# A change to a kernel

A Trainium2 kernel in raw Bass for eight cores. Each change is traced through the code before it is run; then its result is given, and at the end why.

## The inputs

From the reference program:

~~~python
kernel_name = 'mk_audio_tower_d2_tok_audfeat512_r4_4fab04'
~~~

The reference program's inputs, by name, type and shape, before any split over the cores:

~~~text
x: float32 [4, 750, 128]
L0_tok_W_z: float32 [128, 128, 2]
L0_tok_b_z: float32 [128]
L0_tok_W_f: float32 [128, 128, 2]
L0_tok_b_f: float32 [128]
L0_tok_W_o: float32 [128, 128, 2]
L0_tok_b_o: float32 [128]
L0_attn_Wqk: float32 [128, 256]
L0_attn_bqk: float32 [256]
L0_attn_Wv: float32 [128, 128]
L0_attn_bv: float32 [128]
L0_attn_Wo: float32 [128, 128]
L0_attn_bo: float32 [128]
L0_attn_rotations: float32 [8, 4, 16]
L0_ffn_router_w: float32 [128, 4]
L0_ffn_router_b: float32 [4]
L0_ffn_enc_w1: float32 [4, 128, 256]
L0_ffn_enc_b1: float32 [4, 256]
L0_ffn_enc_w2: float32 [4, 256, 256]
L0_ffn_enc_b2: float32 [4, 256]
L0_ffn_enc_g: float32 [4, 256]
L0_ffn_enc_beta: float32 [4, 256]
L0_ffn_attn_in_w: float32 [4, 256, 768]
L0_ffn_attn_in_b: float32 [4, 768]
L0_ffn_attn_out_w: float32 [4, 256, 256]
L0_ffn_attn_out_b: float32 [4, 256]
L0_ffn_lstm_wi_f: float32 [4, 256, 1024]
L0_ffn_lstm_wh_f: float32 [4, 256, 1024]
L0_ffn_lstm_b_f: float32 [4, 1024]
L0_ffn_lstm_wi_b: float32 [4, 256, 1024]
L0_ffn_lstm_wh_b: float32 [4, 256, 1024]
L0_ffn_lstm_b_b: float32 [4, 1024]
L0_ffn_sig_w1: float32 [4, 512, 256]
L0_ffn_sig_b1: float32 [4, 256]
L0_ffn_sig_w2: float32 [4, 256, 256]
L0_ffn_sig_b2: float32 [4, 256]
L0_ffn_tan_w1: float32 [4, 512, 256]
L0_ffn_tan_b1: float32 [4, 256]
L0_ffn_tan_w2: float32 [4, 256, 256]
L0_ffn_tan_b2: float32 [4, 256]
L0_ffn_dec_w1: float32 [4, 256, 256]
L0_ffn_dec_b1: float32 [4, 256]
L0_ffn_dec_w2: float32 [4, 256, 128]
L0_ffn_dec_b2: float32 [4, 128]
L0_ffn_dec_g: float32 [4, 128]
L0_ffn_dec_beta: float32 [4, 128]
L1_attn_W_Q: float32 [128, 128]
L1_attn_W_K: float32 [128, 128]
L1_attn_W_V: float32 [128, 128]
L1_ffn_pos_w: float32 [128, 1, 3]
L1_ffn_pos_b: float32 [128]
L1_ffn_qkv_w: float32 [384, 128]
L1_ffn_qkv_b: float32 [384]
L1_ffn_wo_w: float32 [128, 128]
L1_ffn_wo_b: float32 [128]
~~~

## The kernel

This version passes the check below. Parts that the changes do not touch are left out, as marked.

~~~python
from contextlib import ExitStack
import concourse.bass as bass
from concourse import mybir
ALU = mybir.AluOpType
ACT = mybir.ActivationFunctionType
F32 = mybir.dt.float32
F16 = mybir.dt.float16
BF16 = mybir.dt.bfloat16
AX = mybir.AxisListType.X
P = 128
B, T, E = 1, 749, 4
D_EXPERT = 2 * P
BANK = 512
HD = 16
# ... lines 15 to 24 left out
QUAD = 4
TILES = -(-T // P)
Q_TILES = -(-TH // P)
Q_START = [min(P * t, TH - P) for t in range(Q_TILES)]
K_SIZE = [min(P, T - P * t) for t in range(TILES)]
HALF = 3 * P
Q_PARTS = (0, 0, 0, 1, 1, 2)
K_PARTS = (0, 1, 2, 0, 1, 0)
STACK = HD * len(Q_PARTS)
HROWS = 2 * HD
TP = TILES * P
# ... lines 36 to 55 left out
def stage_tok(nc, x, w_tok, b_tok, h_out):
    with ExitStack() as ctx:
        sems = []
        ctx.callback(end_stage, nc, sems)
        sb = lambda n, shape, dt=F32: ctx.enter_context(nc.sbuf_tensor(f"tok_{n}", shape, dt))
        def sem(n):
            sems.append(nc.alloc_semaphore(f"tok_{n}"))
            return sems[-1]
# ... lines 64 to 112 left out
        def _(dve):
            for b in range(B):
# ... lines 115 to 120 left out
                nc.vector.tensor_tensor_scan(cell[:, k], gate[:, k, 1], inp[:, k], 0.0, ALU.mult, ALU.add).then_inc(step, 1)
# ... lines 122 to 125 left out
def stage_norm(nc, name, h_in, n_out, o_in=None, sum_in=None, w_o=None, cols=None, h_out=None, conv=False, pick=None,
               n_half=None, h_half=None):
    with ExitStack() as ctx:
        sems = []
        ctx.callback(end_stage, nc, sems)
        sb = lambda n, shape, dt=F32: ctx.enter_context(nc.sbuf_tensor(f"{name}_{n}", shape, dt))
        def sem(n):
            sems.append(nc.alloc_semaphore(f"{name}_{n}"))
            return sems[-1]
        norm = n_out is not None
        whole = conv or not norm
        pieces = ((0, h_in.shape[-1]),) if whole else ((0, TH), (T - TH, T))
# ... lines 138 to 142 left out
        col_sb = sb("cols", [P, 5])
# ... lines 144 to 155 left out
        v_ps = ctx.enter_context(nc.psum_tensor(f"{name}_v_ps", [P, 2 * BANK], F32))
# ... lines 157 to 161 left out
        loaded = [sem(f"loaded{b}") for b in range(N)]
# ... lines 163 to 181 left out
        def _(sp):
            if cols is not None:
                sp.dma_start(col_sb[:], cols).then_inc(w_loaded, 16)
# ... lines 185 to 188 left out
            for b, (lo, hi) in enumerate(pieces):
                sp.dma_start(h_sb[:, b], h_in[:, 0, lo:hi]).then_inc(loaded[b], 16)
                if o_in is not None:
                    sp.dma_start(o_sb[:, b], o_in[0][:, lo:hi]).then_inc(loaded[b], 16)
                    sp.dma_start(sum_sb[:, b], sum_in[0][:, lo:hi]).then_inc(loaded[b], 16)
# ... lines 194 to 205 left out
            if pick is not None:
                for n, (dst, src) in enumerate(((n_half, own[:, 0]), (h_half, own[:, 1]))):
                    sp.wait_ge(own_done, 2 * n + 2)
                    sp.dma_start(dst, src).then_inc(own_stored, 16)
                sp.wait_ge(own_stored, 32)
        @block.tensor
        def _(pe):
# ... lines 213 to 219 left out
            def mean(b):
# ... lines 221 to 226 left out
                else:
                    pe.wait_ge(loaded[b], LOADS)
# ... lines 229 to 233 left out
            def variance(b):
# ... lines 235 to 237 left out
                for lo, hi in COLUMNS:
                    mm = nc.tensor.matmul(v_ps[:, lo:hi], avg[:], sq[:, b, lo:hi], start=True, stop=True)
# ... lines 240 to 249 left out
        def _(act):
# ... lines 251 to 257 left out
            for b in range(N if norm else 0):
# ... lines 259 to 261 left out
                nc.scalar.activation(r_sb[:, b], v_ps[:, 0:width], ACT.Sqrt, bias=eps_sb[:]).then_inc(root_done, 1)
        @block.vector
        def _(dve):
# ... lines 265 to 269 left out
            if cols is not None:
                dve.wait_ge(w_loaded, W_LOADS)
            def share(b):
                dve.wait_ge(loaded[b], LOADS)
# ... lines 274 to 276 left out
            def differ(b):
                k = b
                if o_in is not None:
                    dve.wait_ge(o_mm, b + 1)
                    dve.wait_ge(loaded[b], LOADS)
                    nc.vector.scalar_tensor_tensor(h_sb[:, b], o_ps[k][:, 0:width], col_sb[:, 0:1], h_sb[:, b],
                                                   ALU.add, ALU.add).then_inc(h_done, 1)
# ... lines 284 to 289 left out
            for b in range(N):
# ... lines 291 to 302 left out
                if conv:
                    dve.wait_ge(n_done, b + 1)
                    nc.vector.tensor_scalar(y_sb[:, k], n_sb[:, k, 0:width], col_sb[:, 2:3], col_sb[:, 1:2],
                                            ALU.mult, ALU.add).then_inc(conv_step, 1)
                    for tap in (1, 2):
                        dve.wait_ge(conv_step, 3 * b + tap)
                        nc.vector.scalar_tensor_tensor(y_sb[:, k], n_sb[:, k, tap:width + tap], col_sb[:, 2 + tap:3 + tap],
                                                       y_sb[:, k], ALU.mult, ALU.add).then_inc(conv_step, 1)
                    dve.wait_ge(conv_step, 3 * b + 3)
                    nc.vector.tensor_tensor(y_sb[:, k], n_sb[:, k, 1:width + 1], y_sb[:, k], ALU.add).then_inc(ready, 1)
            if pick is not None:
                dve.wait_ge(pick_loaded, 16)
                dve.wait_ge(ready, N)
                for n, whole in enumerate((y_sb[:, 0], h_sb[:, 0])):
                    nc.vector.tensor_scalar(own[:, n], whole[:, 0:TH], pick_sb[:, 0:1], None, ALU.mult).then_inc(own_done, 1)
# ... lines 318 to 324 stand in the diff
    G = heads // 4
    TT = [(lo, min(lo + P, T)) for lo in range(0, T, P)]
    NT = len(TT)
    QK = 2 * MC
    with ExitStack() as ctx:
        sems = []
        ctx.callback(end_stage, nc, sems)
        sb = lambda n, shape, dt=F32: ctx.enter_context(nc.sbuf_tensor(f"{name}_{n}", shape, dt))
        def sem(n):
            sems.append(nc.alloc_semaphore(f"{name}_{n}"))
            return sems[-1]
        w_sb = sb("w", [P, experts, KC, 3 * F])
        col_sb = sb("cols", [P, experts, 2 * MC])
        vb_sb = sb("vb", [P, experts, F])
        s_sb = sb("s", [P, 2, KC, T])
        q_sb = sb("q", [P, TH])
# ... lines 341 to 347 stand in the diff
        s_loaded = [sem(f"s_loaded{k}") for k in range(2)]
        qk_mm = sem("qk_mm")
        whole_done = sem("whole_done")
        part_done = [sem(f"part{p}_done") for p in range(3)]
        rest_done = sem("rest_done")
        part_stored = [sem(f"part_stored{m}") for m in range(QK)]
# ... lines 354 to 360 stand in the diff
        def width(m):
            return TH if q_src is not None and m < MC else T
        def put_source(sp, e):
            sp.dma_start(s_sb[:, e % 2], src[e].rearrange("k p b t -> p k (b t)")).then_inc(s_loaded[e % 2], 16)
        @block.sync
        def _(sp):
            put_source(sp, 0)
            if q_src is not None:
                sp.dma_start(q_sb[:], q_src).then_inc(s_loaded[0], 16)
            for e in range(experts):
                sp.dma_start(w_sb[:, e], w_qkv[e].rearrange("(k p) n -> p k n", p=P)).then_inc(w_loaded[e], 16)
                sp.dma_start(col_sb[:, e], cols[e]).then_inc(w_loaded[e], 16)
                sp.dma_start(vb_sb[:, e], v_bias[e:e + 1].partition_broadcast(P)).then_inc(w_loaded[e], 16)
                if e == 0 and experts > 1:
                    put_source(sp, 1)
            for e in range(experts):
                u = G * e
                for m in range(max(QK + 1, NT)):
                    if m < NT:
# ... lines 380 to 387 stand in the diff
                        g = 2 * (qk % MC)
                        sp.wait_ge(part_done[2], QK * e + qk + 1)
                        for half in range(2):
                            sp.dma_start(dst[u + g + half].rearrange("s r t -> r s t"),
                                         part[half * 64:half * 64 + 64, qk, :, 0:width(qk)]).then_inc(part_stored[qk], 16)
                if e + 2 < experts:
                    put_source(sp, e + 2)
                if early is not None and 1 <= e <= early.first and G * e > early.put:
                    for m in range(QK):
                        sp.wait_ge(part_stored[m], 32 * e + 1)
                    for m in range(NT):
                        sp.wait_ge(v_stored[m], 16 * len(rows_of(TT[m][1] - TT[m][0])) * e + 1)
                    early.put_unit(sp, early.put, early.put)
                    early.put += 1
            for m in range(QK):
                sp.wait_ge(part_stored[m], 32 * JOBS + 1)
            for m in range(NT):
                sp.wait_ge(v_stored[m], 16 * len(rows_of(TT[m][1] - TT[m][0])) * JOBS + 1)
        @block.tensor
        def _(pe):
            for job in range(JOBS):
                e = n = job
                pe.wait_ge(w_loaded[e], 48)
                pe.wait_ge(s_loaded[n % 2], 32 if q_src is not None else 16 * (n // 2 + 1))
                for m in range(max(QK, NT)):
# ... lines 413 to 422 left out
                    if m < NT:
# ... lines 424 to 428 left out
                        for c in range(KC):
                            mm = nc.tensor.matmul(v_ps[m % 2][0:hi - lo, 0:F], s_sb[:, n % 2, c, lo:hi],
                                                  w_sb[:, e, c, 2 * F:3 * F], start=(c == 0), stop=(c == KC - 1))
                        mm.then_inc(v_mm, 1)
        @block.scalar
        def _(act):
            for job in range(JOBS):
                for m in range(QK):
                    count = QK * job + m + 1
                    k = m % 2
                    act.wait_ge(whole_done, count + 1)
                    act.wait_ge(part_stored[m], job * 32 + 1)
                    nc.scalar.activation(part[:, m, 0, 0:width(m)], whole[:, k, 0:width(m)], ACT.Copy).then_inc(part_done[0], 1)
                    act.wait_ge(rest_done, count)
# ... lines 443 to 450 stand in the diff
                def last_part(m):
                    k = m % 2
                    dve.wait_ge(part_done[1], QK * job + m + 1)
                    nc.vector.tensor_tensor(part[:, m, 2, 0:width(m)], rest[:, k, 0:width(m)], part[:, m, 1, 0:width(m)], ALU.subtract
                                            ).then_inc(part_done[2], 1)
                for m in range(max(QK, NT)):
                    if m < QK:
                        k = m % 2
                        dve.wait_ge(qk_mm, QK * job + m + 1)
                        nc.vector.tensor_scalar(whole[:, k, 0:width(m)], qk_ps[k][:, 0:width(m)], col_sb[:, e, m:m + 1],
                                                scale if m < MC else 1.0, ALU.add, ALU.mult).then_inc(whole_done, 1)
                    if m < NT:
# ... lines 463 to 471 stand in the diff
                    if m < QK:
                        dve.wait_ge(part_done[0], QK * job + m + 1)
                        nc.vector.tensor_tensor(rest[:, k, 0:width(m)], whole[:, k, 0:width(m)], part[:, m, 0, 0:width(m)], ALU.subtract).then_inc(rest_done, 1)
def stage_encode(nc, n_in, w1, w2, cols, e_out):
    D = D_EXPERT
    with ExitStack() as ctx:
        sems = []
        ctx.callback(end_stage, nc, sems)
        sb = lambda n, shape, dt=F32: ctx.enter_context(nc.sbuf_tensor(f"enc_{n}", shape, dt))
        def sem(n):
            sems.append(nc.alloc_semaphore(f"enc_{n}"))
            return sems[-1]
        w1_sb = sb("w1", [P, E, D])
        w2_sb = sb("w2", [P, E, 2, D])
        col_sb = sb("cols", [P, E, 8])
# ... lines 487 to 507 left out
        def _(sp):
            sp.dma_start(n_sb[:, 0], n_in[:, 0]).then_inc(n_loaded[0], 16)
            for e in range(E):
                sp.dma_start(w1_sb[:, e], w1[e]).then_inc(w_loaded[e], 16)
                sp.dma_start(w2_sb[:, e], w2[e].rearrange("(k p) n -> p k n", p=P)).then_inc(w_loaded[e], 16)
                sp.dma_start(col_sb[:, e], cols[e]).then_inc(w_loaded[e], 16)
# ... lines 514 to 568 left out
        def _(act):
# ... lines 570 to 575 left out
            def scaled(e):
                for m in range(2):
                    act.wait_ge(y_done, e * 2 + m + 1)
                    act.wait_ge(stored[e % 2], 16 * (e // 2))
                    nc.scalar.activation(h_sb[:, e % 2, m], x_sb[:, e % 2, m], ACT.Identity, bias=col_sb[:, e % E, 6 + m:7 + m],
                                         scale=col_sb[:, e % E, 4 + m:5 + m]).then_inc(h_done, 1)
# ... lines 582 to 621 left out
def stage_lstm_inputs(nc, o_in, sum_in, w_o, w_i, cols, xw, wh, w_mv, half_scale, w_inv):
# ... lines 623 to 625 left out
    with ExitStack() as ctx:
        sems = []
        ctx.callback(end_stage, nc, sems)
        sb = lambda n, shape, dt=F32: ctx.enter_context(nc.sbuf_tensor(f"xw_{n}", shape, dt))
        def sem(n):
            sems.append(nc.alloc_semaphore(f"xw_{n}"))
            return sems[-1]
        wo_sb = sb("wo", [P, E, 2, D])
        wi_sb = sb("wi", [P, E, 2, 2, 4 * D])
        col_sb = sb("cols", [P, E, 18])
# ... lines 636 to 643 left out
        scale = sb("scale", [P, 2 * E])
# ... lines 645 to 662 left out
        def parts(n):
            d, e = divmod(n, E)
            pairs = w_mv[:, d, e].rearrange("p k j w x -> p (k j) w x")
            return raw[:, n % RAW].rearrange("p (y x) -> p y x", x=GATE_COLS * 32), pairs[:, :, 0], pairs[:, :, 1]
        def put_o(sp, i, e):
            for c in range(2):
                for dst, src in ((o_sb, o_in), (sum_sb, sum_in)):
                    lo, hi = XW_CHUNKS[i]
                    sp.dma_start(dst[:, e % 2, c, 0:hi - lo], src[e, 0].rearrange("(c p) t -> c p t", p=P)[c][:, lo:hi]
                                 ).then_inc(o_loaded[e % 2], 16)
        @block.sync
        def _(sp):
            for e in range(E):
                sp.dma_start(col_sb[:, e], cols[e]).then_inc(cols_loaded, 16)
# ... lines 677 to 701 left out
        def _(pe):
            for i in range(trips):
# ... lines 704 to 715 left out
                for e in range(E):
                    job = i * E + e
                    for n in range(16):
                        d, m = divmod(n, 8)
# ... lines 720 to 731 left out
        def put_x(eng, i, e, n):
            d, m = divmod(n, 8)
# ... lines 734 to 758 left out
        def _(act):
            act.wait_ge(twice_done, 1)
            for i in range(trips):
# ... lines 762 to 771 left out
                for e in range(E):
                    for n in range(16):
                        out, src, bias, scale = put_x(act, i, e, n)
                        nc.scalar.activation(out, src, ACT.Identity, bias=bias, scale=scale).then_inc(x_out, 1)
# ... lines 776 to 778 left out
                        if n == 12 and 2 <= job < N + 2:
                            act.wait_ge(scaled, 3 * (job - 1))
                            whole, high, _ = parts(job - 2)
                            nc.scalar.activation(high, whole, ACT.Copy).then_inc(hi_done, 1)
        @block.vector
        def _(dve):
# ... lines 785 to 790 left out
            def scales(n):
                d, e = divmod(n, E)
                base = SCALE_STEPS * n
                own, inv = scale[:, n:n + 1], w_inv[:, n:n + 1]
# ... lines 795 to 807 left out
            def low_parts(n):
                src, hi, lo = parts(n)
                dve.wait_ge(hi_done, n + 1)
                dve.wait_ge(scaled, 3 * n + 3)
                nc.vector.tensor_tensor(lo, src, hi, ALU.subtract).then_inc(lo_done, 1)
# ... lines 813 to 831 left out
def stage_decode(nc, hist, spare, w_inv, n_in, h_in, w_s1, w_s2, w_t1, w_t2, w_d1, w_d2, w_r, cols, h_out):
    D = D_EXPERT
    S1, S2, T1, T2, D1, D2, GG, BETA, RB = 0, 2, 4, 6, 8, 10, 11, 12, 13
    with ExitStack() as ctx:
        sems = []
        ctx.callback(end_stage, nc, sems)
        sb = lambda n, shape, dt=F32: ctx.enter_context(nc.sbuf_tensor(f"dec_{n}", shape, dt))
        def sem(n):
            sems.append(nc.alloc_semaphore(f"dec_{n}"))
            return sems[-1]
# ... lines 842 to 846 left out
        col_sb = sb("cols", [P, E, 14])
# ... lines 848 to 889 left out
        def _(sp):
            for e in range(E):
                sp.dma_start(col_sb[:, e], cols[e]).then_inc(cols_loaded, 16)
            sp.dma_start(wr_sb[:], w_r).then_inc(cols_loaded, 16)
            sp.dma_start(n_sb[:, 0:width(0)], n_in[:, 0, 0:width(0)]).then_inc(n_loaded, 16)
            for e in range(E):
                for dst, src in ((s1, w_s1), (t1, w_t1)):
                    sp.dma_start(dst[:, e], src[e].rearrange("(k p) n -> p k n", p=P)).then_inc(first_loaded[e], 16)
                for dst, src in ((s2, w_s2), (t2, w_t2), (d1, w_d1), (d2, w_d2)):
                    sp.dma_start(dst[:, e], src[e].rearrange("(k p) n -> p k n", p=P)).then_inc(w_loaded[e], 16)
# ... lines 900 to 1058 left out
        def _(dve):
# ... lines 1060 to 1074 left out
            def tail(i, e):
# ... lines 1076 to 1084 left out
                nc.vector.tensor_scalar(x, x, col_sb[:, e % E, GG:GG + 1], col_sb[:, e % E, BETA:BETA + 1], ALU.mult, ALU.add
# ... lines 1086 to 1091 left out
                if e:
                    nc.vector.tensor_tensor(acc[:, 0:wide], acc[:, 0:wide], x, ALU.add).then_inc(fin, 1)
                else:
                    nc.vector.memset(top[:, 0, 0:1], 0.0).then_inc(fin, 1)
            def finish(i):
# ... lines 1097 to 1099 left out
                nc.vector.tensor_tensor(h_sb[:, 0:wide], h_sb[:, 0:wide], acc[:, 0:wide], ALU.add).then_inc(ready, 1)
            def trip(i, first_trip):
# ... lines 1102 to 1107 left out
                for e in range(E):
                    dve.wait_ge(log_mm, i * E + e + 2)
                    nc.vector.tensor_scalar(log[:, e, 0:wide], u_ps[e][:, 0:wide], col_sb[:, e, RB:RB + 1], None, ALU.add
# ... lines 1111 to 1125 left out
                for k in range(2):
                    nc.vector.tensor_tensor(top[:, k, 0:wide], log[:, 2 * k, 0:wide], log[:, 2 * k + 1, 0:wide], ALU.add).then_inc(soft, 1)
                dve.wait_ge(soft, at + 9)
                nc.vector.tensor_tensor(top[:, 0, 0:wide], top[:, 0, 0:wide], top[:, 1, 0:wide], ALU.add).then_inc(soft, 1)
# ... lines 1130 to 1134 left out
                for e in range(E):
# ... lines 1136 to 1144 left out
                    for m in range(2):
                        dve.wait_ge(d_mm, job * 2 + m + 2)
                        dve.wait_ge(y_mm, job + 1)
                        nc.vector.tensor_scalar(dh[:, m, 0:wide], d_ps[m][:, 0:wide], col_sb[:, e, D1 + m:D1 + m + 1], 0.0, ALU.add, ALU.max
# ... lines 1149 to 1152 left out
                    nc.vector.tensor_scalar(x_sb[:, e % 2, 0:wide], y_ps[:, 0:wide], col_sb[:, e, D2:D2 + 1], None, ALU.add
# ... lines 1154 to 1159 left out
def stage_retention(nc, n_in, h_in, w_q, w_k, w_v, decay, h_out):
    TT = [(lo, min(lo + P, T)) for lo in range(0, T, P)]
    NT = len(TT)
    OFF = P * (NT - 1)
    with ExitStack() as ctx:
        sems = []
        ctx.callback(end_stage, nc, sems)
        sb = lambda n, shape, dt=F32: ctx.enter_context(nc.sbuf_tensor(f"ret_{n}", shape, dt))
        def sem(n):
            sems.append(nc.alloc_semaphore(f"ret_{n}"))
            return sems[-1]
# ... lines 1171 to 1175 left out
        v_sb = sb("v", [P, NT, P])
# ... lines 1177 to 1181 left out
        v_ps = [ctx.enter_context(nc.psum_tensor(f"ret_v_ps{k}", [P, BANK], F32)) for k in range(2)]
        w_loaded = sem("w_loaded")
        loaded = [sem(f"loaded{b}") for b in range(B)]
        qk_mm, qk_out, v_mm, v_out = sem("qk_mm"), sem("qk_out"), sem("v_mm"), sem("v_out")
# ... lines 1186 to 1189 left out
        def _(sp):
# ... lines 1191 to 1193 left out
            for b in range(B):
                sp.dma_start(n_sb[:, b], n_in[:, b]).then_inc(loaded[b], 16)
                sp.dma_start(h_sb[:, b], h_in[:, b]).then_inc(loaded[b], 16)
# ... lines 1197 to 1201 left out
        def _(pe):
            pe.wait_ge(w_loaded, 64)
            for b in range(B):
                pe.wait_ge(loaded[b], 32)
# ... lines 1206 to 1211 left out
                for c, (lo, hi) in enumerate(TT):
                    if NT * b + c >= 2:
                        pe.wait_ge(v_out, NT * b + c - 1)
                    nc.tensor.matmul(v_ps[c % 2][0:hi - lo, 0:P], n_sb[:, b, lo:hi], w_sb[:, 2], start=True, stop=True
# ... lines 1216 to 1226 left out
                pe.wait_ge(v_out, NT * b + NT)
                if b:
                    pe.wait_ge(ready, b)
                for c in range(NT):
# ... lines 1231 to 1234 left out
                    for lo, hi in COLS_OF:
                        mm = nc.tensor.matmul(o_ps[:, lo:hi], v_sb[0:k1 - k0, c], a_sb[0:k1 - k0, c % 2, lo:hi],
# ... lines 1237 to 1250 left out
        def _(dve):
            for b in range(B):
                for c, (lo, hi) in enumerate(TT):
# ... lines 1254 to 1256 left out
                    nc.vector.tensor_copy(v_sb[0:hi - lo, c], v_ps[c % 2][0:hi - lo, 0:P]).then_inc(v_out, 1)
# ... lines 1258 to 1266 left out
                for c in range(NT):
                    if c + 1 < NT:
                        weighted(c + 1)
                    k0, k1 = TT[c]
                    dve.wait_ge(sg_done, NT * b + c + 1)
                    if NT * b + c >= 2:
                        dve.wait_ge(o_mm, NT * b + c - 1)
                    nc.vector.tensor_tensor(a_sb[0:k1 - k0, c % 2], sd[0:k1 - k0, c % 2], sg[0:k1 - k0, c % 2], ALU.mult
# ... lines 1275 to 1283 stand in the diff
        sb = lambda n, shape, dt=F32: stack.enter_context(nc.sbuf_tensor(f"{name}_{n}", shape, dt))
        self.q_sb = sb("q", [self.rows, self.ahead, QUAD, TP], BF16)
        self.k_sb = sb("k", [self.rows, self.ahead, QUAD, T], BF16)
        self.v_sb = sb("v", [P, self.ahead, TILES, P])
        self.loaded = [nc.alloc_semaphore(f"{name}_loaded{k}") for k in range(self.ahead)]
    def put_unit(self, sp, k, u):
        for (parts, src), dst in zip(self.parts, (self.q_sb, self.k_sb)):
            for slot, part in enumerate(parts):
# ... lines 1292 to 1301 stand in the diff
        ctx.callback(end_stage, nc, sems)
        sb = lambda n, shape, dt=F32: ctx.enter_context(nc.sbuf_tensor(f"{name}_{n}", shape, dt))
        def sem(n):
            sems.append(nc.alloc_semaphore(f"{name}_{n}"))
            return sems[-1]
        ROWS, AHEAD = early.rows, early.ahead
        q_sb, k_sb, v_sb, loaded = early.q_sb, early.k_sb, early.v_sb, early.loaded
        sems.extend(loaded)
        probT = sb("probT", [P, 3, QUAD, T])
        negmax = sb("negmax", [P, QUAD * TILES])
# ... lines 1312 to 1316 left out
        N = QUAD * TILES
# ... lines 1318 to 1321 left out
        ones_done = sem("ones_done")
# ... lines 1323 to 1332 left out
        LOADS = 16 * (2 * len(Q_PARTS) + 2)
        def put_sums(sp, k, u):
            for h in range(QUAD):
                for row, out in ((HROWS * h, o_out), (HROWS * h + HD, sum_out)):
                    sp.dma_start(out[u:u + 1, h * HD:(h + 1) * HD].rearrange("o r t -> (o r) t"),
                                 u_sb[row:row + HD, k]).then_inc(stored[k], 16)
        STORES = 16 * 2 * QUAD
        def put_rows(sp, k):
            for block32 in range(4):
                for part in range(MAX_PARTS):
                    sp.dma_start(q_sb[STACK + part:STACK + part + 1, k].rearrange("p h (t x) -> p (h t) x", t=TILES)
# ... lines 1344 to 1347 left out
        trips = units // AHEAD
# ... lines 1349 to 1359 left out
        def _(sp):
            for k in range(early.put, early.first):
                early.put_unit(sp, k, k)
            sp.wait_ge(turned, 1)
            put_rows(sp, 0)
            def unit(i, k, first, last):
                u = AHEAD * i + k
                before = not (first and k == 0)
                if before:
                    sp.wait_ge(summed, len(PARTS) * TILES * u)
                if (not last or k == 0) and u + AHEAD - 1 >= early.first:
                    early.put_unit(sp, (k + AHEAD - 1) % AHEAD, u + AHEAD - 1)
# ... lines 1372 to 1378 left out
            sp.wait_ge(u_copied, 2 * units)
            put_sums(sp, (units - 1) % 2, units - 1)
            for k in range(2):
                sp.wait_ge(stored[k], STORES * (units // 2))
        def max_job(k, n, last):
            ahead_units, tile = divmod(n + LEAD, N)
# ... lines 1385 to 1387 left out
        def logits(pe, k, n, where):
            h, t = divmod(n, TILES)
            for lo, hi in COLS_OF:
                mm = nc.tensor.matmul(where[0:K_SIZE[t], lo:hi], q_sb[0:STACK, k, h, P * t:P * t + K_SIZE[t]],
                                      k_sb[0:STACK, k, h, lo:hi], start=True, stop=True)
            mm.then_inc(logit_ready, 1)
        @block.tensor
        def _(pe):
            for a in range(LEAD):
                if a % N == 0:
                    pe.wait_ge(loaded[a // N], LOADS)
                if a >= 3:
# ... lines 1400 to 1412 stand in the diff
            def unit(i, k, first, last):
                u = AHEAD * i + k
                g0 = N * u
                for n in range(N):
                    c, h = divmod(n, QUAD)
                    very_first = first and k == 0
                    job, before = max_job(k, n, last), max_job(k, n - 1, last)
                    if job:
                        if not (very_first and n < 2):
                            pe.wait_ge(exp_done, g0 + n - 1)
                        ahead, tile = job
                        if tile == 0:
                            pe.wait_ge(loaded[ahead % AHEAD], LOADS * (i + ahead // AHEAD + 1))
                        logits(pe, ahead % AHEAD, tile, ring[2 * n % 3])
                    key_tile, part = (n - 1) // QUAD - 1, (n - 1) % QUAD
                    if not (very_first and key_tile < 0):
                        if part == 0:
                            pe.wait_ge(exp_done, g0 + QUAD * c)
                        if key_tile == 0 and part % 2 == 0 and not very_first:
                            pe.wait_ge(u_copied, 2 * u - 1 + part // 2)
                        weigh(k if key_tile >= 0 else (k - 1) % AHEAD, key_tile % TILES, part)
# ... lines 1434 to 1438 left out
                        pe.wait_ge(exp_done, g0 + n - 2)
                    for lo, hi in COLS_OF:
                        mm = nc.tensor.matmul(ring[(2 * n + 1) % 3][0:K_SIZE[c], lo:hi], k_sb[:, k, h, P * c:P * c + K_SIZE[c]],
                                              q_sb[:, k, h, lo:hi], start=True, stop=True)
                    mm.then_inc(key_ready, 1)
            trip_kinds(pe, unit)
            weigh(AHEAD - 1, TILES - 2, len(PARTS) - 1)
            pe.wait_ge(exp_done, N * units)
            for part in range(len(PARTS)):
# ... lines 1448 to 1453 stand in the diff
            def unit(i, k, first, last):
                u = AHEAD * i + k
                for n in range(N):
                    c, h = divmod(n, QUAD)
                    act.wait_ge(key_ready, N * u + n + 1)
                    if h == 0 and not (first and k == 0 and c < 3):
                        act.wait_ge(summed, len(PARTS) * (TILES * u + c - 2))
                    nc.scalar.activation(probT[0:K_SIZE[c], c % 3, h], ring[(2 * n + 1) % 3][0:K_SIZE[c], 0:T], ACT.Exp
                                         ).then_inc(exp_done, 1)
            trip_kinds(act, unit)
        @block.vector
        def _(dve):
# ... lines 1466 to 1468 left out
            def maximum(u, n, where):
                t = n % TILES
# ... lines 1471 to 1473 left out
                nc.vector.tensor_reduce(negmax[0:K_SIZE[t], n:n + 1], where[0:K_SIZE[t], 0:T], AX, ALU.max, negate=True
# ... lines 1475 to 1485 left out
            def copy_sums(i, k, first, half):
                u = AHEAD * i + k
                lo, hi = HALVES[half]
                dve.wait_ge(summed, len(PARTS) * TILES * (u + 1) - 2 + 2 * half)
# ... lines 1490 to 1502 left out
                        maximum(AHEAD * i + ahead, tile, ring[2 * n % 3])
                        if tile == N - 1:
                            turn_maxima(AHEAD * i + ahead)
                    if n in (3, 5) and not (first and k == 0):
                        if k:
                            copy_sums(i, k - 1, first, n // 4)
                        else:
                            copy_sums(i - 1, AHEAD - 1, False, n // 4)
# ... lines 1511 to 1517 stand in the diff
        sb = lambda n, shape, dt=F32: ctx.enter_context(nc.sbuf_tensor(f"{name}_{n}", shape, dt))
        def sem(n):
            sems.append(nc.alloc_semaphore(f"{name}_{n}"))
            return sems[-1]
        q_sb = sb("q", [STACK, 2, QUAD, TH], BF16)
        k_sb = sb("k", [STACK, 2, QUAD, T], BF16)
        v_sb = sb("v", [P, 2, TILES, P])
        prob = sb("prob", [P, 2, T])
        probT = sb("probT", [P, 2, QUAD, TILES, P])
        negmax = sb("negmax", [P, 2])
        u_sb = sb("u", [P, 2, TH])
        id_sb = sb("id", [P, P])
        best = sb("best", [P, 2, 2, 8])
        left = sb("left", [P, 2, T])
        expo = sb("expo", [P, 2, T])
        expo_left = sb("expo_left", [P, 2, T])
        pause = sb("pause", [P, 2, 3])
        s_ps = [ctx.enter_context(nc.psum_tensor(f"{name}_s_ps{k}", [P, 2 * BANK], F32)) for k in range(2)]
# ... lines 1536 to 1541 stand in the diff
        exp_done = sem("exp_done")
        t_ready = [sem(f"t_ready{k}") for k in range(2)]
        t_copied = [sem(f"t_copied{k}") for k in range(2)]
        u_ready = sem("u_ready")
        u_copied = sem("u_copied")
        o_stored = [sem(f"o_stored{k}") for k in range(2)]
        first_done = sem("first_done")
        negmax_done = sem("negmax_done")
        second_done = sem("second_done")
        left_done = sem("left_done")
        exp_left_done = sem("exp_left_done")
        sel_done = sem("sel_done")
        TPU = QUAD * Q_TILES
        def put_stack(sp, k, u):
            for parts, src, dst in ((Q_PARTS, q_parts, q_sb), (K_PARTS, k_parts, k_sb)):
                for slot, part in enumerate(parts):
# ... lines 1558 to 1567 stand in the diff
                for row, out in ((2 * HD * h, o_out), (2 * HD * h + HD, sum_out)):
                    sp.dma_start(out[u:u + 1, h * HD:(h + 1) * HD].rearrange("o r t -> (o r) t"),
                                 u_sb[row:row + HD, k]).then_inc(o_stored[k], 16)
        STORES = 16 * 2 * QUAD
        start_from_one(nc, (o_stored,))
        block = ctx.enter_context(nc.Block())
        pairs = units // 2
        @block.sync
        def _(sp):
            sp.dma_start(id_sb[:], ident).then_inc(const_loaded, 16)
# ... lines 1578 to 1581 left out
                    sp.wait_ge(u_ready, Q_TILES * (2 * i + k + 1))
                    put_stack(sp, k, 2 * i + 2 + k)
                    sp.wait_ge(u_copied, Q_TILES * (2 * i + k + 1))
                    put_out(sp, k, 2 * i + k)
            for k in range(2):
                sp.wait_ge(u_copied, Q_TILES * (units - 2 + k + 1))
                put_out(sp, k, units - 2 + k)
            for k in range(2):
                sp.wait_ge(o_stored[k], STORES * pairs + 1)
# ... lines 1591 to 1596 stand in the diff
                def logits(n):
                    k, (t, h) = n // TPU, divmod(n % TPU, QUAD)
                    if n % TPU == 0:
                        pe.wait_ge(qkv_loaded[k], LOADS * i + LOADS)
                    if n >= 2:
                        pe.wait_ge(exp_done, base + n - 1)
                    for a, b in ((0, BANK), (BANK, T)):
                        mm = nc.tensor.matmul(s_ps[n % 2][:, a:b], q_sb[:, k, h, Q_START[t]:Q_START[t] + P],
                                              k_sb[:, k, h, a:b], start=True, stop=True)
                    mm.then_inc(s_ready, 1)
                def turn(n):
                    pe.wait_ge(sel_done, base + n + 1)
                    for half in range(2):
                        if n >= 1:
                            pe.wait_ge(t_copied[half], base + n)
                        for c in range(3 * half, 3 * half + 3):
                            mm = nc.tensor.transpose(t_ps[half][0:K_SIZE[c], (c - 3 * half) * P:(c - 3 * half + 1) * P],
                                                     prob[:, n % 2, c * P:c * P + K_SIZE[c]], id_sb[:])
                        mm.then_inc(t_ready[half], 1)
                def weigh(m):
                    k, t = divmod(m, Q_TILES)
                    for half in range(2):
                        pe.wait_ge(t_copied[half], base + QUAD * (m + 1))
                    if m >= 1:
                        pe.wait_ge(u_copied, ubase + m)
# ... lines 1622 to 1628 stand in the diff
                logits(1)
                logits(2)
                for n in range(N):
                    if n + 3 < N:
                        logits(n + 3)
                    turn(n)
                    if n % QUAD == 1 and n > QUAD:
                        weigh(n // QUAD - 1)
                weigh(2 * Q_TILES - 1)
                pe.wait_ge(exp_done, base + N)
                for half in range(2):
                    pe.wait_ge(t_copied[half], base + N)
# ... lines 1641 to 1646 stand in the diff
                for n in range(N):
                    pool.wait_ge(exp_left_done, base + n + 1)
                    pool.wait_ge(exp_done, base + n + 1)
                    if n >= 2:
                        for half in range(2):
                            pool.wait_ge(t_ready[half], base + n - 1)
                    nc.gpsimd.tensor_tensor(prob[:, n % 2], expo[:, n % 2], expo_left[:, n % 2], ALU.subtract).then_inc(sel_done, 1)
        @block.scalar
        def _(act):
            for i in range(pairs):
                N = 2 * TPU
                base, ubase = i * N, i * (2 * Q_TILES)
                def copy_halves(n):
                    t, h = divmod(n, QUAD)
# ... lines 1661 to 1667 left out
                    nc.scalar.activation(probT[0:K_SIZE[5], t % 2, h, 5], t_ps[1][0:K_SIZE[5], 2 * P:3 * P], ACT.Copy
# ... lines 1669 to 1688 left out
        def _(dve):
            for i in range(pairs):
                N = 2 * TPU
                base, ubase = i * N, i * (2 * Q_TILES)
                def copy_sums(m):
                    k, t = divmod(m, Q_TILES)
# ... lines 1695 to 1711 left out
                for n in range(N):
# ... lines 1713 to 1716 left out
                    if n % QUAD == 0 and n > QUAD:
                        copy_sums(n // QUAD - 2)
# ... lines 1719 to 1729 left out
def stage_lstm(nc, w_mv, half_scale, xw, hist):
# ... lines 1731 to 1740 left out
    with ExitStack() as ctx:
        sems = []
        ctx.callback(end_stage, nc, sems)
        def sem(n):
            sems.append(nc.alloc_semaphore(f"lstm_{n}"))
            return sems[-1]
        def each_group(n, shape, dt=F32):
            return [ctx.enter_context(nc.sbuf_tensor(f"lstm_{n}{g}", shape(size), dt)) for g, size in enumerate(N)]
# ... lines 1749 to 1775 left out
        def columns(g, part):
# ... lines 1777 to 1826 left out
        def _(pool):
# ... lines 1828 to 1840 left out
            def low(g, j):
# ... lines 1842 to 1844 left out
                nc.gpsimd.tensor_tensor(columns(g, 0), now(g, j), columns(g, 1), ALU.subtract).then_inc(lo_done[g], 1)
# ... lines 1846 to 1869 left out
        def _(act):
            def gate_tanh(g, j):
                act.wait_ge(z_done[g], j + 1)
                nc.scalar.activation(gates[g][:, 0:O_GATE * N[g]], z_sb[g][:, 0:O_GATE * N[g]], ACT.Tanh, scale=0.5).then_inc(tanh_done[g], 1)
# ... lines 1874 to 1876 left out
            def cell_tanh(g, j):
                act.wait_ge(c_done[g], j + 1)
                nc.scalar.activation(tc_sb[g][:], gates[g][:, O_GATE * N[g]:], ACT.Tanh, scale=0.5).then_inc(h_factors[g], 1)
# ... lines 1880 to 1890 left out
        def _(dve):
            def turn(g, j, m0, m1):
                return nc.vector.transpose(zt[g][:, j % 2, m0:m1, 0:PARTS_IN * SLOT], z_ps[g][:, m0 * 32:m1 * 32])
            def total(g, j, m0, m1):
                terms = zt[g][:, j % 2, m0:m1].rearrange("p m (x n) -> p m n x", n=SLOT)[:, :, 0:N[g]]
                return nc.vector.tensor_reduce(z_sb[g][:, m0 * N[g]:m1 * N[g]].rearrange("p (m c) -> p m c", c=N[g]), terms, AX, ALU.add)
# ... lines 1897 to 1909 left out
            def products(g, j):
                dve.wait_ge(tanh_done[g], j + 1)
                nc.vector.scalar_tensor_tensor(prod[g][:], gates[g][:, 0:4 * N[g]], 1.0, gates[g][:, 4 * N[g]:8 * N[g]], ALU.add, ALU.mult
                                               ).then_inc(prod_done[g], 1)
            def cell(g, j):
                dve.wait_ge(prod_done[g], j + 1)
                nc.vector.scalar_tensor_tensor(gates[g][:, 6 * N[g]:8 * N[g]], prod[g][:, 2 * N[g]:4 * N[g]], 0.5, prod[g][:, 0:2 * N[g]],
                                               ALU.mult, ALU.add).then_inc(c_done[g], 1)
            def high(g, j):
                o, tc = factors(g)
                dve.wait_ge(h_factors[g], 2 * j + 2)
                nc.vector.tensor_tensor(columns(g, 1), o, tc, ALU.mult).then_inc(hi_done[g], 2 if j + 1 < T else 1)
# ... lines 1922 to 1955 left out
                out_total(C, j)
                cell(C, j)
            high(C, T - 1)
def audio_tower(nc, a, out):
    def scratch(name, shape, dt=F32):
        return nc.dram_tensor(f"scratch_{name}", list(shape), dt, kind="Internal").ap()
    def attention(name, src, w, cols, v_bias, experts, heads, scale, own=None):
        units = experts * B * heads // QUAD
# ... lines 1964 to 1970 stand in the diff
            early = EarlyUnits(nc, kept, name, q, k, v, units) if own is None else None
            stage_qkv(nc, f"{name}p", src, w, cols, v_bias, q, k, v, experts, heads, scale, own, early)
            if own is not None:
                stage_topk_attention(nc, name, q, k, v, o, sums, a["ident"], units)
            else:
                stage_softmax_attention(nc, name, o, sums, units, early)
        return o, sums
    h0, h1, h2, h3 = (scratch(f"h{n}", (P, B, T)) for n in range(4))
    n0, n1, n2, n3 = (scratch(f"n{n}", (P, B, T)) for n in range(4))
    h_own, n_own = scratch("h_own", (P, TH)), scratch("n_own", (P, TH))
# ... lines 1981 to 1987 left out
    enc = scratch("enc", (E, 2, P, B, T))
    stage_encode(nc, n1, a["enc_w1"], a["enc_w2"], a["cols_enc"], enc)
    oe = attention("atte", enc, a["attn_in_w"], a["cols_qkve"], a["bve"], E, 16, 1.0 / 4.0)
    xw = scratch("xw", (2, E, P, T, GATE_COLS))
    recurrent = ExitStack()
    with recurrent:
        keep = lambda name, shape, dt=F32: recurrent.enter_context(nc.sbuf_tensor(f"lstm_{name}", shape, dt))
# ... lines 1995 to 2004 left out
    stage_norm(nc, "norm3", h3, n3, cols=a["cols_o1"], conv=True, pick=a["pick"], n_half=n_own, h_half=h_own)
    o1 = attention("att1", as_source(n3), a["w_qkv1"], a["cols_qkv1"], a["bv1"], 1, 8, float(P) ** -0.5, own=n_own)
    stage_norm(nc, "norm4", h_own.rearrange("p (b t) -> p b t", b=B), None, *by_batch(o1), a["wo1"], a["cols_o1"], out)
def kernel(**inputs):
# ... lines 2009 to 2013 left out
    columns = lambda v: v.reshape(-1, P).T
# ... lines 2015 to 2017 left out
    off = P * (TILES - 1)
# ... lines 2019 to 2021 left out
    arrays = {
        "w_tok": np.stack([g[n].transpose(1, 2, 0) for n in taps], axis=1),
        "b_tok": np.stack([g["L0_tok_b_z"], g["L0_tok_b_f"], g["L0_tok_b_o"]], axis=1),
        "w_qkv0": np.concatenate([g["L0_attn_Wqk"], g["L0_attn_Wv"]], axis=1)[None],
        "cols_qkv0": columns(g["L0_attn_bqk"])[None],
        "bv0": g["L0_attn_bv"][None],
        "wo0": g["L0_attn_Wo"],
        "cols_o0": np.concatenate([columns(g["L0_attn_bo"])] + [zero] * 4, axis=1),
# ... lines 2030 to 2035 left out
        "wi_f": ffn("lstm_wi_f"), "wi_b": ffn("lstm_wi_b"), "wh": np.stack([tiles(ffn("lstm_wh_f")), tiles(ffn("lstm_wh_b"))]),
# ... lines 2037 to 2045 left out
        "cols_o1": np.concatenate([columns(g["L1_ffn_wo_b"]), columns(g["L1_ffn_pos_b"]), g["L1_ffn_pos_w"][:, 0]], axis=1),
        "w_qkv1": g["L1_ffn_qkv_w"].T[None],
        "cols_qkv1": columns(g["L1_ffn_qkv_b"][:2 * P])[None],
        "bv1": g["L1_ffn_qkv_b"][None, 2 * P:],
        "wo1": g["L1_ffn_wo_w"].T,
        "ident": np.eye(P, dtype=np.float32),
# ... lines 2052 to 2054 left out
    for name, array in arrays.items():
        feed[f"in_{name}"] = np.ascontiguousarray(array)
        a[name] = nc.dram_tensor(f"in_{name}", list(array.shape), mybir.dt.from_np(array.dtype), kind="ExternalInput").ap()
# ... lines 2058 to 2066 left out
    return np.stack([np.concatenate([own[2 * b], own[2 * b + 1][2 * TH - T:]]) for b in range(BATCHES)])
~~~

## The check

Each version is built for the chip and then run in the instruction-level simulator with its race detector on. The run must end, and the outputs must be finite and agree with the reference within bounds. A version can fail by a data race, a semaphore race, a deadlock, NaN or inf, wrong values, a read of memory that it has not written, or a refusal by the build. The simulator fills memory that was never written with NaN and refuses most reads of bytes that still belong to an earlier tile.

## Change 1, to the kernel above

~~~diff
--- before.py
+++ after.py
@@ -318,7 +318,7 @@
                     dve.wait_ge(own_done, 2 * n + 1)
                     nc.vector.scalar_tensor_tensor(own[:, n], whole[:, T - TH:T], pick_sb[:, 1:2], own[:, n], ALU.mult, ALU.add
                                                    ).then_inc(own_done, 1)
-def stage_qkv(nc, name, src, w_qkv, cols, v_bias, q_parts, k_parts, v_aug, experts, heads, scale, q_src=None, early=None):
+def stage_qkv(nc, name, src, w_qkv, cols, v_bias, q_parts, k_parts, v_out, experts, heads, scale, q_src=None, early=None):
     KC = src.shape[1]
     F = heads * HD
     MC = F // P
@@ -341,7 +341,7 @@
         whole = sb("whole", [P, 2, T])
         rest = sb("rest", [P, 2, T])
         part = sb("part", [P, QK, 3, T], BF16)
-        v_sb = sb("v", [P, NT, G, 4, 2 * HD])
+        v_sb = sb("v", [P, NT, F])
         qk_ps = [ctx.enter_context(nc.psum_tensor(f"{name}_qk_ps{k}", [P, 2 * BANK], F32)) for k in range(2)]
         v_ps = [ctx.enter_context(nc.psum_tensor(f"{name}_v_ps{k}", [P, BANK], F32)) for k in range(2)]
         w_loaded = [sem(f"w_loaded{e}") for e in range(experts)]
@@ -354,7 +354,6 @@
         v_mm = sem("v_mm")
         v_done = sem("v_done")
         v_stored = [sem(f"v_stored{m}") for m in range(NT)]
-        ones_done = sem("ones_done")
         start_from_one(nc, (part_stored, v_done, v_stored, whole_done,))
         block = ctx.enter_context(nc.Block())
         JOBS = experts
@@ -380,8 +379,7 @@
                         lo, hi = TT[m]
                         sp.wait_ge(v_done, NT * e + m + 2)
                         for a, b in rows_of(hi - lo):
-                            sp.dma_start(v_aug[u:u + G, lo + a:lo + b].rearrange("g t n -> t g n"),
-                                         v_sb[a:b, m].rearrange("p g h d -> p g (h d)")).then_inc(v_stored[m], 16)
+                            sp.dma_start(v_out[e, lo + a:lo + b], v_sb[a:b, m]).then_inc(v_stored[m], 16)
                     if 1 <= m <= QK:
                         qk = m - 1
                         dst = q_parts if qk < MC else k_parts
@@ -443,8 +441,6 @@
                     nc.scalar.activation(part[:, m, 1, 0:width(m)], rest[:, k, 0:width(m)], ACT.Copy).then_inc(part_done[1], 1)
         @block.vector
         def _(dve):
-            nc.vector.memset(v_sb[:], 1.0).then_inc(ones_done, 1)
-            dve.wait_ge(ones_done, 1)
             for job in range(JOBS):
                 e = job
                 dve.wait_ge(w_loaded[e], 48)
@@ -463,9 +459,7 @@
                         lo, hi = TT[m]
                         dve.wait_ge(v_mm, NT * job + m + 1)
                         dve.wait_ge(v_stored[m], job * 16 * len(rows_of(hi - lo)) + 1)
-                        nc.vector.tensor_tensor(v_sb[0:hi - lo, m, :, :, 0:HD],
-                                                v_ps[m % 2][0:hi - lo, 0:F].rearrange("p (g h d) -> p g h d", g=G, h=4),
-                                                vb_sb[0:hi - lo, e].rearrange("p (g h d) -> p g h d", g=G, h=4), ALU.add
+                        nc.vector.tensor_tensor(v_sb[0:hi - lo, m], v_ps[m % 2][0:hi - lo, 0:F], vb_sb[0:hi - lo, e], ALU.add
                                                 ).then_inc(v_done, 1)
                     if 1 <= m <= QK:
                         last_part(m - 1)
@@ -1275,9 +1269,14 @@
                                             ).then_inc(a_done, 1)
                 dve.wait_ge(o_mm, NT * b + NT)
                 nc.vector.tensor_tensor(h_sb[:, b], h_sb[:, b], o_ps[:, 0:T], ALU.add).then_inc(ready, 1)
+def values_of_unit(v, u):
+    e, g = divmod(u, v.shape[-1] // (QUAD * HD))
+    return v[e, :, QUAD * HD * g:QUAD * HD * (g + 1)]
+def values_and_ones(columns, h):
+    return columns.rearrange("p (y x) -> p y x", y=2)[:, :, HD * h:HD * (h + 1)]
 class EarlyUnits:
-    def __init__(self, nc, stack, name, q_parts, k_parts, v_aug, units):
-        self.parts, self.v_aug = ((Q_PARTS, q_parts), (K_PARTS, k_parts)), v_aug
+    def __init__(self, nc, stack, name, q_parts, k_parts, v, units):
+        self.parts, self.v = ((Q_PARTS, q_parts), (K_PARTS, k_parts)), v
         self.rows, self.ahead = STACK + MAX_PARTS, min(UNITS_AHEAD, units)
         self.first = max(self.ahead - 1, min(2, units))
         self.put = 0
@@ -1292,10 +1291,10 @@
                 sp.dma_start(dst[slot * HD:(slot + 1) * HD, k, :, 0:T],
                              src[u:u + 1, part].rearrange("o (h r) t -> r (o h) t", r=HD)
                              ).then_inc(self.loaded[k], 16)
-        sp.dma_start(self.v_sb[:, k, 0:TILES - 1], self.v_aug[u:u + 1, 0:(TILES - 1) * P].rearrange("o (c p) n -> p (o c) n", p=P)
+        v = values_of_unit(self.v, u)
+        sp.dma_start(self.v_sb[:, k, 0:TILES - 1, 0:QUAD * HD], v[0:(TILES - 1) * P].rearrange("(c p) n -> p c n", p=P)
                      ).then_inc(self.loaded[k], 16)
-        sp.dma_start(self.v_sb[0:K_SIZE[-1], k, TILES - 1], self.v_aug[u:u + 1, (TILES - 1) * P:T].rearrange("o p n -> (o p) n")
-                     ).then_inc(self.loaded[k], 16)
+        sp.dma_start(self.v_sb[0:K_SIZE[-1], k, TILES - 1, 0:QUAD * HD], v[(TILES - 1) * P:T]).then_inc(self.loaded[k], 16)
 def stage_softmax_attention(nc, name, o_out, sum_out, units, early):
     with ExitStack() as ctx:
         sems = []
@@ -1400,13 +1399,13 @@
                     pe.wait_ge(max_ready, a - 2)
                 logits(pe, a // N, a % N, ring[a % 3])
             pe.wait_ge(max_ready, LEAD)
-            pe.wait_ge(ones_done, 1)
+            pe.wait_ge(ones_done, 2)
             def weigh(k, c, part):
                 lo, hi = PARTS[part]
                 at = lo + (BANK - HALVES[1][0]) * (part // 2)
                 for h in range(QUAD):
                     mm = nc.tensor.matmul(u_ps[HROWS * h:HROWS * (h + 1), at:at + hi - lo],
-                                          v_sb[0:K_SIZE[c], k, c, HROWS * h:HROWS * (h + 1)],
+                                          values_and_ones(v_sb[0:K_SIZE[c], k, c], h),
                                           probT[0:K_SIZE[c], c % 3, h, lo:hi], start=(c == 0 and part % 2 == 0),
                                           stop=(c == TILES - 1 and part % 2 == 1))
                 mm.then_inc(summed, 1)
@@ -1448,6 +1447,7 @@
                 weigh(AHEAD - 1, TILES - 1, part)
         @block.gpsimd
         def _(pool):
+            nc.gpsimd.memset(v_sb[:, :, :, QUAD * HD:], 1.0).then_inc(ones_done, 1)
             nc.gpsimd.memset(k_sb[STACK:ROWS], 1.0).then_inc(ones_done, 1)
         @block.scalar
         def _(act):
@@ -1511,7 +1511,7 @@
             trip_kinds(dve, unit)
             for half in range(2):
                 copy_sums(trips - 1, AHEAD - 1, False, half)
-def stage_topk_attention(nc, name, q_parts, k_parts, v_aug, o_out, sum_out, ident, units):
+def stage_topk_attention(nc, name, q_parts, k_parts, v, o_out, sum_out, ident, units):
     with ExitStack() as ctx:
         sems = []
         ctx.callback(end_stage, nc, sems)
@@ -1536,6 +1536,7 @@
         t_ps = [ctx.enter_context(nc.psum_tensor(f"{name}_t_ps{k}", [P, BANK], F32)) for k in range(2)]
         u_ps = ctx.enter_context(nc.psum_tensor(f"{name}_u_ps", [P, BANK], F32))
         const_loaded = sem("const_loaded")
+        ones_done = sem("ones_done")
         qkv_loaded = [sem(f"qkv_loaded{k}") for k in range(2)]
         s_ready = sem("s_ready")
         max_ready = sem("max_ready")
@@ -1558,10 +1559,10 @@
                     sp.dma_start(dst[slot * HD:(slot + 1) * HD, k],
                                  src[u:u + 1, part].rearrange("o (h r) t -> r (o h) t", r=HD)
                                  ).then_inc(qkv_loaded[k], 16)
-            sp.dma_start(v_sb[:, k, 0:TILES - 1], v_aug[u:u + 1, 0:(TILES - 1) * P].rearrange("o (c p) n -> p (o c) n", p=P)
+            of_unit = values_of_unit(v, u)
+            sp.dma_start(v_sb[:, k, 0:TILES - 1, 0:QUAD * HD], of_unit[0:(TILES - 1) * P].rearrange("(c p) n -> p c n", p=P)
                          ).then_inc(qkv_loaded[k], 16)
-            sp.dma_start(v_sb[0:K_SIZE[-1], k, TILES - 1], v_aug[u:u + 1, (TILES - 1) * P:T].rearrange("o p n -> (o p) n")
-                         ).then_inc(qkv_loaded[k], 16)
+            sp.dma_start(v_sb[0:K_SIZE[-1], k, TILES - 1, 0:QUAD * HD], of_unit[(TILES - 1) * P:T]).then_inc(qkv_loaded[k], 16)
         LOADS = 16 * (2 * len(Q_PARTS) + 2)
         def put_out(sp, k, u):
             for h in range(QUAD):
@@ -1591,6 +1592,7 @@
         @block.tensor
         def _(pe):
             pe.wait_ge(const_loaded, 16)
+            pe.wait_ge(ones_done, 1)
             for i in range(pairs):
                 N = 2 * TPU
                 base, ubase = i * N, i * (2 * Q_TILES)
@@ -1622,7 +1624,7 @@
                     for c in range(TILES):
                         for h in range(QUAD):
                             mm = nc.tensor.matmul(u_ps[32 * h:32 * h + 32, (m % 4) * P:(m % 4 + 1) * P],
-                                                  v_sb[0:K_SIZE[c], k, c, 32 * h:32 * h + 32],
+                                                  values_and_ones(v_sb[0:K_SIZE[c], k, c], h),
                                                   probT[0:K_SIZE[c], m % 2, h, c], start=(c == 0), stop=(c == TILES - 1))
                     mm.then_inc(u_ready, 1)
                 logits(0)
@@ -1641,6 +1643,7 @@
                 pe.wait_ge(u_copied, ubase + 2 * Q_TILES)
         @block.gpsimd
         def _(pool):
+            nc.gpsimd.memset(v_sb[:, :, :, QUAD * HD:], 1.0).then_inc(ones_done, 1)
             for i in range(pairs):
                 N = 2 * TPU
                 base = i * N
@@ -1964,7 +1967,7 @@
         queries = T if own is None else TH
         q = scratch(f"{name}_q", (units, 3, QUAD * HD, queries), BF16)
         k = scratch(f"{name}_k", (units, 3, QUAD * HD, T), BF16)
-        v = scratch(f"{name}_v", (units, T, P))
+        v = scratch(f"{name}_v", (experts, T, heads * HD))
         o = scratch(f"{name}_o", (units, QUAD * HD, queries))
         sums = scratch(f"{name}_sums", (units, QUAD * HD, queries))
         with ExitStack() as kept:
~~~

### Trace

1. Hunks in order.
 - `stage_qkv` renames `v_aug` to `v_out`.
 - Its `v_sb` shrinks to `[P, NT, F]`.
 - Its `ones_done` is dropped.
 - The value store becomes one plain copy per row block into `v_out[e, ...]`.
 - The DVE memset of ones and its wait go.
 - The DVE bias add becomes two-dimensional.
 - Helpers `values_of_unit` and `values_and_ones` are added, and `EarlyUnits` takes `v`.
 - `put_unit` loads only columns 0:64 of each `v_sb` tile.
 - The softmax stage waits `ones_done` at 2, reads its stationary operand through `values_and_ones`, and gains a Pool memset.
 - The top-k stage gets the same load, a new `ones_done`, a PE wait, the operand and a Pool memset.
 - The DRAM scratch `v` becomes `(experts, T, heads * HD)`.

2. Value production in `stage_qkv`. F = heads * 16, so heads = 16 gives F = 256 and heads = 8 gives 128. The add reads `v_ps[m % 2][0:hi - lo, 0:F]` and `vb_sb[0:hi - lo, e]`, both `[rows, F]`, and writes `v_sb[0:hi - lo, m]`, also `[rows, F]`. One input is PSUM and one is SBUF, so the Trainium skill's limit of one PSUM tensor input to a VectorE instruction is kept. All start at partition 0. At m = 5 there are 749 - 640 = 109 rows, and the store takes only rows within `hi - lo`, so it reads no unwritten row. The split `rows_of` is left out, but its use is unchanged.

3. Does the removed memset leave something unwritten or a wait unmet? The only printed wait on the qkv `ones_done` is the removed `dve.wait_ge(ones_done, 1)`. It was not in `start_from_one(nc, (part_stored, v_done, v_stored, whole_done,))`. The ones half of `v_sb` no longer exists there. Increment counts of `v_mm`, `v_done` and `v_stored` are untouched: still one DMA of 16 per row block. The wait `job * 16 * len(rows_of(hi - lo)) + 1` before the add therefore still means that every earlier store of slot m landed, since job's own store is issued only after its `v_done`. The next overwrite is ordered.

4. Scratch layout. The store for expert e, tile m goes to `v_out[e, lo + a:lo + b]`, i.e. rows of F floats. Expert 0 covers rows 0 to 748, and the last tile ends at 749 = T, in bounds. `values_of_unit`: `v.shape[-1] // 64` is 256 / 64 = 4 for 16 heads, equal to G = heads // 4. Unit 0 gives e = 0, columns 0:64; unit 5 gives e = 1, g = 1, columns 64:128; unit 15 gives e = 3, g = 3, columns 192:256. For 8 heads and one expert G = 2: units 0 and 1 give columns 0:64 and 64:128. The old bias add used `(g h d)` over the same F columns, so head h of unit g comes from column 64g + 16h in both.

5. Can an early load read values not yet stored? In `stage_qkv`, at e = 1 with `G * e > early.put`, unit 0 belongs to expert 0. SP waits `v_stored[m]` at 16 * rows * 1 + 1 for all m. Could expert 1's partial increments make that up? Expert 1's store needs `v_done`, whose DVE add first waited for the same value, so expert 0's increments were all in by then. Since a unit with `put < G * e` lies in an expert below e, its whole `v[e']` plane is in DRAM. Expert 1's concurrent stores hit another plane. Later units are read after the closing waits with `JOBS`, so that order holds as well.

6. Load shapes. `v[0:(TILES - 1) * P]` is `[640, 64]`, rearranged to `[128, 5, 64]`; destination `v_sb[:, k, 0:5, 0:64]` is `[128, 5, 64]`. The tail is `[109, 64]` on both sides. The inner dim is contiguous, 256 bytes, and the destination's partition is dim 0. There are still two DMAs, so `LOADS = 16 * (2 * 6 + 2)` = 224 stays right in both stages. The skill says that transfers below 512 B make the SDMA do a read-modify-write. It does not say that bytes outside the named destination are rewritten, and columns 64:128 are not named by the DMA.

7. Are the ones written before they are read in the softmax stage? Pool issues `memset(v_sb[:, :, :, QUAD * HD:], 1.0)` then the `k_sb[STACK:ROWS]` memset, each adding 1. PE waits `ones_done` at 2 ahead of any `weigh` and ahead of the key matmuls that read `k_sb` rows from 96. A value of 2 needs both completions, whichever Q7 core is ahead, so neither can stand for the other. The printed code has no other waiter on `ones_done`; lines 1349 to 1359 and 1466 to 1468 are left out. The memset covers all `ahead` slots and 6 tiles on 128 partitions, in SBUF, which Pool may write.

8. Does that memset race with DMAs? Early units may land in `v_sb` during `stage_qkv`, and units 0 onward land while Pool runs. DMA touches columns 0:64, Pool touches 64:128, so the bytes are disjoint. Later loads into a reused slot, e.g. slot (k + AHEAD - 1) % AHEAD, rewrite only columns 0:64 after `sp.wait_ge(summed, ...)`; the ones therefore persist for every unit with no second write.

9. The stationary operand. `v_sb[0:K_SIZE[c], k, c]` is `[K, 128]`. With y = 2 it becomes `[K, 2, 64]`, and `[:, :, 16h:16h + 16]` is `[K, 2, 16]`. For h = 0 the columns are 0..15 and 64..79; for h = 3, 48..63 and 112..127. Columns 64 and up are ones, so the 32 output rows are 16 values then 16 sums, as before. `put_sums` reads `HROWS * h` and `HROWS * h + HD`, which agrees.

10. Is a two-dim stationary pattern legal? Partition is dim 0, the later steps are 64 and 1 elements, and the skill describes an operand as one start address plus step/count pairs, with later dims along the partition. Column count is 2 * 16 = 32, matching the output's 32 partitions at 32h. The operand is float32 both before and now. Whether the builder insists on a flat `[K, M]` is not settled by a printed line; the instruction form itself permits the pattern. K = 109 at c = 5 reads only loaded rows 0..108.

11. Top-k stage. `ones_done` is made by `sem`, hence in `sems`. Pool's memset of `[128, 2, 6, 64]` stands before its loop and waits on nothing, so PE's `pe.wait_ge(ones_done, 1)` cannot form a cycle: Pool's later waits come after the increment in its queue. Its neighbour, the `prob` subtraction, touches other tensors, so no Pool-to-Pool hazard arises. `put_stack` writes columns 0:64 only. Each `weigh` follows `logits` that waited `qkv_loaded[k]`, and `put_stack(sp, k, 2 * i + 2 + k)` waits `u_ready`, so slot reuse stays ordered.

12. Names and space. `G` in `stage_qkv` is still used for u. The local `v` in `put_unit` shadows nothing needed. Each printed use of `v_aug` is replaced. SBUF shrinks in qkv from 2F to F per tile; the other stages do not grow. One semaphore leaves and one enters, in different stages.

13. Weighing: counts, layouts and slot reuse agree in each stage, and no certain fault was met. The riskiest new access is the stationary read `values_and_ones(v_sb[0:K_SIZE[c], k, c], h)` of ones written by Pool; `pe.wait_ge(ones_done, 2)` and, in top-k, `pe.wait_ge(ones_done, 1)` close its order. The remaining doubt is the builder's view of the three-dim stationary operand. The forecast is a pass.

Verdict before the run: it passes the check (chance of passing: 87 in 100).

### Result

The version was refused by the build.

~~~text
AssertionError: matmul: the stationary operand (lhsT) lowers to [[1536, 128], [64, 2], [1, 16]], which must be a [K, M] pattern with exactly one free dimension (got 3 dims including the partition dim); slice or rearrange lhsT so its free dims merge (the compiler back end: "RHS AP can only have one free dimension")
  line 1443, in _: trip_kinds(pe, unit)
  line 1350, in trip_kinds: unit(0, k, True, trips == 1)
  line 1432, in unit: weigh(k if key_tile >= 0 else (k - 1) % AHEAD, key_tile % TILES, part)
  line 1407, in weigh: mm = nc.tensor.matmul(u_ps[HROWS * h:HROWS * (h + 1), at:at + hi - lo],
~~~

## Trying a fix

The build refuses the stationary operand of `weigh`: `[[1536, 128], [64, 2], [1, 16]]` is 128 partitions, then two free dimensions, where a matmul takes one. Change 1's `values_and_ones` brings it about: it joins 16 values at column 16h with 16 ones at 64 + 16h. The step inside a block is 1, the next block starts 64 later, so the dimensions cannot merge. Step 10 left this open. A repair has to give each head 32 columns at one step, keeping the ones at 64:128. With head h's value d at column 4d + h, step 4 from h runs through 16 values below 64 and then 16 ones. The order is made once, in the bias add of `stage_qkv`; both loads stay plain, and the shared helper also mends top-k's `weigh`.

~~~diff
--- before.py
+++ after.py
@@ -460,5 +460,7 @@
                         dve.wait_ge(v_mm, NT * job + m + 1)
                         dve.wait_ge(v_stored[m], job * 16 * len(rows_of(hi - lo)) + 1)
-                        nc.vector.tensor_tensor(v_sb[0:hi - lo, m], v_ps[m % 2][0:hi - lo, 0:F], vb_sb[0:hi - lo, e], ALU.add
+                        nc.vector.tensor_tensor(v_sb[0:hi - lo, m].rearrange("p (g d h) -> p g h d", g=G, h=4),
+                                                v_ps[m % 2][0:hi - lo, 0:F].rearrange("p (g h d) -> p g h d", g=G, h=4),
+                                                vb_sb[0:hi - lo, e].rearrange("p (g h d) -> p g h d", g=G, h=4), ALU.add
                                                 ).then_inc(v_done, 1)
                     if 1 <= m <= QK:
@@ -1274,5 +1276,5 @@
     return v[e, :, QUAD * HD * g:QUAD * HD * (g + 1)]
 def values_and_ones(columns, h):
-    return columns.rearrange("p (y x) -> p y x", y=2)[:, :, HD * h:HD * (h + 1)]
+    return columns.rearrange("p (x h) -> p h x", h=QUAD)[:, h]
 class EarlyUnits:
     def __init__(self, nc, stack, name, q_parts, k_parts, v, units):
~~~

The operand now lowers to a partition dimension and `[4, 32]`, one free dimension, in both attention stages. Output rows stay 16 values then 16 sums for each head, and no semaphore count, DMA shape or buffer size changes. New risks are the three free dimensions of the add's output and a builder limit on a stationary step of 4. A fault in the top-k stage, which the build had not reached, could also show. These weigh lightly. Chance of passing: 88 in 100.

The patched version failed with a data race.

~~~text
RaceCondition: Serialization hazard (Pool instruction with Q7 core 6 writing SBUF partitions 96-111 then Pool instruction with Q7 core 0 writing SBUF partitions 96-111): the earlier instruction is Pool instruction #5 and engine Pool is only synchronized with Pool instructions through #4 when the current instruction issues; two Q7 cores both reading, or both writing, the same 16 SBUF partitions at the same time can corrupt data and hang the Pool engine (seen on trn2 hardware). Make the Pool engine wait for the earlier instruction's completion before it issues the current one.
Earlier instruction:
I-916 :  PL Memset out=[dt.float32@att0_v_set+64:[[1536, 128], [128, 12], [1, 64]]] mode=Const constant=1065353216  update:S[att0_ones_done]++1
Current instruction:
I-917 :  PL Memset out=[dt.bfloat16@att0_k_set+575232:[[5992, 2], [1, 5992]]] mode=Const constant=16256  update:S[att0_ones_done]++1
~~~

### A second try, on top of the first

The first fault is gone: the build accepts the operand, and the race it hid now shows. Change 1 put `memset(v_sb[:, :, :, QUAD * HD:], 1.0)` (I-916) directly ahead of `memset(k_sb[STACK:ROWS], 1.0)` (I-917). Q7 cores are counted from an operand's start partition. I-916 starts at 0, so core 6 writes partitions 96-111; I-917 starts at 96 (575232 / 5992), so core 0 writes there. Pool is synchronized only through #4, while I-916 is #5. PE's wait for 2 orders readers, not these writers. Pool has to wait for the first count of `ones_done` between them; swapping them would keep the hazard. In top-k the memset and the `prob` subtraction both start at partition 0, so they need no such wait.

~~~diff
--- before.py
+++ after.py
@@ -1451,4 +1451,5 @@
         def _(pool):
             nc.gpsimd.memset(v_sb[:, :, :, QUAD * HD:], 1.0).then_inc(ones_done, 1)
+            pool.wait_ge(ones_done, 1)
             nc.gpsimd.memset(k_sb[STACK:ROWS], 1.0).then_inc(ones_done, 1)
         @block.scalar
~~~

At that wait only I-916 can have raised `ones_done`, so the count of 1 proves it complete before I-917 issues; PE's wait for 2 stays exact. The wait depends on nothing else, so no cycle forms. It rests on the semaphore starting at 0, which the original PE wait for 1 makes likely. What remains is a fault later in the run, such as wrong values from the reordered columns; the head arithmetic speaks against that. Chance of passing: 90 in 100.

The patched version passed the check.

The run confirms both patches together: the operand builds, the wait between the two Pool memsets closes the race, and the values agree. The patch cures both faults and keeps the change; it gives up the overlap of those two memsets and the contiguous output of the bias add. That `ones_done` starts at 0 in the softmax stage rests on lines left out; the pass fits it, since from 1 the new wait would hold nothing back. No printed line shows another place to mend. The one-dimension operand had already built in the first try's run. The patched version was not run on a chip.

## Why change 1 failed

The rule that decides the refusal comes from the message: lhsT must be a `[K, M]` pattern with exactly one free dimension. The Trainium skill's general operand layout, one start address with several step/count pairs, is wider than what a matmul accepts for this operand. Before the change, `v_sb[0:K_SIZE[c], k, c, HROWS * h:HROWS * (h + 1)]` was one contiguous run of 32 columns, so the limit never bound.

The race has a rule of its own. Two Pool instructions in a row are not a barrier between Q7 cores, and each counts its cores from its operand's start partition. When the starts differ and the partitions overlap, two cores can both be reading, or both be writing, the same 16 partitions at once, even in different tensors, so Pool has to wait for the earlier one's completion. Before the change, `memset(k_sb[STACK:ROWS], 1.0)` was the only instruction of that Pool block.

On a chip. The build refuses this version, so no program exists and nothing reaches a chip.

The trace in hindsight. Step 10 asked the right question and let it go: "Whether the builder insists on a flat `[K, M]` is not settled by a printed line; the instruction form itself permits the pattern." It took the general operand layout as permission for a matmul's stationary operand, a narrower case. Step 9 had already derived `[K, 2, 16]`, but checked only that columns and output rows agreed. The code gave a warning: both `weigh` functions went from one contiguous run to two gapped ones. Step 13 named this operand as the remaining doubt, yet the forecast was 87 for a pass.

The race was missed in step 7. It found rightly that PE's wait for 2 needs both completions, "whichever Q7 core is ahead", but did not ask what orders the two memsets against each other, although one starts at partition 0 and the other at 96. Step 11 did look at a Pool neighbour and gave the wrong reason: that it "touches other tensors" does not exclude this hazard. Its conclusion for top-k holds because both instructions start at partition 0. The load count in step 6 and the layout in step 4 hold, though the patched version permutes the columns within each group of 64.

To carry over. When a change repacks a matmul's stationary operand, write out its lowered [step, count] pairs and check that the free dims merge into one. If they do not, as with 16 columns plus 16 columns 64 away, the builder's `[K, M]` check refuses it, even though general operand patterns allow more dims. When a change adds a Pool instruction, compare its start partition with its Pool neighbours': where the starts differ so that two different Q7 cores would both read, or both write, the same 16 partitions, a wait on completion belongs between them, even if the tensors differ.
